# A change to a kernel

A Trainium2 kernel in raw Bass. Each change is traced through the code before it is run; then its result is given, and at the end why.

## The inputs

From the reference program:

~~~python
kernel_name = 'mk_flamingo_gated_d4_seqx_r8_5fb62d'
~~~

The reference program's inputs, by name, type and shape:

~~~text
x: float32 [4, 256, 256]
itok_BxS_13_99985: int32 [4, 256]
ctx_2048: float32 [4, 256, 256]
mask_Bx1xSxS_fk0: float32 [4, 1, 256, 256]
g_xattn: float32 [4]
g_ffn: float32 [4]
L0_ffn_gate_w: float32 [32, 256]
L0_ffn_Wg: float32 [32, 256, 96]
L0_ffn_Wu: float32 [32, 256, 96]
L0_ffn_Wd: float32 [32, 96, 256]
L0_ffn_cWg: float32 [16, 256, 128]
L0_ffn_cWu: float32 [16, 256, 128]
L0_ffn_cWd: float32 [16, 128, 256]
L1_xattn_Wq: float32 [256, 256]
L1_xattn_bq: float32 [256]
L1_xattn_Wkv: float32 [256, 512]
L1_xattn_bkv: float32 [512]
L1_xattn_Wp: float32 [256, 256]
L1_xattn_bp: float32 [256]
L1_ffn_gate_weight: float32 [128, 256]
L1_ffn_gate_up_proj: float32 [48, 192, 256]
L1_ffn_down_proj: float32 [48, 256, 96]
L1_ffn_old_to_new: int32 [128]
L2_xattn_Wq: float32 [256, 256]
L2_xattn_Wk: float32 [256, 256]
L2_xattn_Wv: float32 [256, 256]
L2_xattn_Wo: float32 [256, 256]
L2_xattn_gate: float32 [1, 32, 1, 1]
L2_ffn_gate_w: float32 [2, 256]
L2_ffn_w_gate: float32 [2, 1024, 256]
L2_ffn_w_up: float32 [2, 1024, 256]
L2_ffn_w_down: float32 [2, 256, 1024]
L3_ffn_w_gate: float32 [256, 8]
L3_ffn_w_gate_up: float32 [8, 256, 256]
L3_ffn_w_down: float32 [8, 128, 256]
L3_ffn_w_sh_gate_up: float32 [256, 1024]
L3_ffn_w_sh_down: float32 [512, 256]
~~~

## The kernel

This version passes the check below. Parts that the changes do not touch are left out, as marked.

~~~python
from contextlib import ExitStack
import numpy as np
import concourse.bass as bass
from concourse import mybir
F32 = mybir.dt.float32
F16 = mybir.dt.float16
I16 = mybir.dt.int16
I32 = mybir.dt.int32
ALU = mybir.AluOpType
ACT = mybir.ActivationFunctionType
AX = mybir.AxisListType
RMAX = bass.bass_isa.ReduceOp.max
P = 128
D = 256
KT = D // P
B, S = 4, 256
T = B * S
NT = T // P
HALF = 512
# ... lines 20 to 50 left out
HPG = 4
L2_HEADS, L2_DIM = 16, 16
L2_GROUPS = L2_HEADS // HPG
L2_UNITS = HPG * NT
L4_HEADS, L4_DIM = 32, 8
L4_GROUPS = L4_HEADS // HPG
L4_UNITS = HPG * B
AW_COLS = {"l2q": 0, "l2k": 256, "l2v": 512, "l2p": 768, "l4q": 1024, "l4k": 1280, "l4v": 1536, "l4o": 1792}
AWN = 2048
def build(nc, w_blocks, w_router, w_attn, x_in, ctxt, tok_ids, mask, g_all, l2_bias_rows, l2_bias_v,
          l4_gate, o2n_col, o2n_row, k_sel, k_rope, k_ident, k_ident16, k_tri, k_iota, out):
    ctx = ExitStack()
    with ctx:
        def sb(name, shape, dt=F32):
            return ctx.enter_context(nc.sbuf_tensor(name, shape, dt))
        def sem(name):
            return ctx.enter_context(nc.semaphore(name))
        s2_all = ctx.enter_context(nc.psum_tensor("s2_all", [P, 4, 512], F32))
        bank = [s2_all[:, i, :] for i in range(4)]
        s2 = [s2_all[:, 2 * i:2 * i + 2, :].rearrange("p a k -> p (a k)") for i in range(2)]
# ... lines 71 to 75 left out
        xt_hi = sb("xt_hi", [P, KT, T], F16)
        xt_lo = sb("xt_lo", [P, KT, T], F16)
        c_hi = sb("c_hi", [P, KT, T], F16)
        c_lo = sb("c_lo", [P, KT, T], F16)
# ... lines 80 to 87 left out
        cwt = sb("cwt", [P, T], F16)
        ffbuf = sb("ffbuf", [P, 3 * T])
        silu = ffbuf[:, 0:T].rearrange("p (s c) -> p s c", s=2)
        gated = ffbuf[:, T:2 * T].rearrange("p (s c) -> p s c", s=2)
        hid = ffbuf[:, 2 * T:3 * T].rearrange("p (s c) -> p s c", s=2)
        hid_hi = sb("hid_hi", [P, 2, HALF], F16)
        hid_lo = sb("hid_lo", [P, 2, HALF], F16)
        ident = sb("ident", [P, P])
        ident16 = sb("ident16", [P, P], F16)
        zeros16 = sb("zeros16", [P, HALF], F16)
# ... lines 98 to 112 left out
        small = sb("small", [P, 8, P])
        region = sb("region", [P, 6 * NT * D])
        R = NT * D
        ctxf = region[:, 0:R].rearrange("p (k t) -> p k t", k=KT)
        awf = region[:, R:3 * R].rearrange("p (k n) -> p k n", k=KT)
        rwf = region[:, 3 * R:3 * R + KT * ROUTER_COLS].rearrange("p (k n) -> p k n", k=KT)
        LGW = P + 8
        logits = region[:, 0:NT * LGW].rearrange("p (t e) -> p t e", t=NT)
        replaced = region[:, NT * LGW:2 * NT * LGW].rearrange("p (t e) -> p t e", t=NT)
        expo = region[:, 2 * NT * LGW:2 * NT * LGW + NT * P].rearrange("p (t e) -> p t e", t=NT)
        o = 2 * NT * LGW + NT * P
        old3 = region[:, o:o + NT * 3 * P // 2].bitcast(F16).rearrange("p (a t e) -> p a t e", a=3, t=NT)
        o += NT * 3 * P // 2
        old3t = region[:, o:o + 3 * T // 2].bitcast(F16).rearrange("p (a t) -> p a t", a=3)
        o += 3 * T // 2
        picks = region[:, o:o + NT * KEPT // 2].bitcast(F16).rearrange("p (t e) -> p t e", t=NT)
        o += NT * KEPT // 2
        keep = region[:, o:o + P]
        drop = region[:, o + P:o + 2 * P]
        o2n_r = region[:, o + 2 * P:o + 3 * P].bitcast(I32)
        o2n_c = region[:, o + 3 * P:o + 3 * P + 1].bitcast(I32)
        o2n_f = region[:, o + 3 * P + 1:o + 3 * P + 2]
        iota = region[:, o + 3 * P + 2:o + 3 * P + 2 + KEPT]
        o += 3 * P + 2 + KEPT
        o2n_map = region[:, o:o + KEPT // 2].bitcast(F16)
        o += KEPT // 2
        tri = region[:, o:o + P].bitcast(F16)
        o += P
        new_w = region[:, o:o + NT * KEPT].rearrange("p (t e) -> p t e", t=NT)
        q6 = region[:, 0:R]
        e6 = region[:, R:2 * R]
        ctx6 = region[:, 2 * R:3 * R]
        xq6 = region[:, 3 * R:3 * R + R // 2].bitcast(F16).rearrange("p (t d) -> p t d", t=NT)
        qn = region[:, 0:R].rearrange("p (t d) -> p t d", t=NT)
        kn = region[:, R:2 * R].rearrange("p (t d) -> p t d", t=NT)
        akn = region[:, 2 * R:3 * R].rearrange("p (t d) -> p t d", t=NT)
        tmp = region[:, 3 * R:4 * R].rearrange("p (t d) -> p t d", t=NT)
        vt = region[:, 2 * R:3 * R].rearrange("p (k t) -> p k t", k=KT)
        vint = region[:, 3 * R:3 * R + R // 2].bitcast(F16).rearrange("p (k t) -> p k t", k=KT)
        v16 = region[:, 4 * R:4 * R + R // 2].bitcast(F16).rearrange("p (t d) -> p t d", t=NT)
        vn = [region[:, (8 + n) * (R // 2):(9 + n) * (R // 2)].bitcast(F16).rearrange("p (t d) -> p t d", t=NT)
              for n in range(4)]
        on = xn
        bias_rows = sb("bias_rows", [P, 3, D])
        bias_v = sb("bias_v", [P, KT])
        rope = sb("rope", [P, 2, 2, L4_DIM])
        gate4 = sb("gate4", [P, L4_HEADS])
        ag = sb("ag", [P, 16 * T], F16)
        staging = [[ag[:, (3 * s + n) * T:(3 * s + n + 1) * T].rearrange("p (t h c) -> p t h c", t=NT, h=HPG)
                    for s in range(2)] for n in range(3)]
        turned = [[ag[:, (6 + 3 * s + n) * T:(7 + 3 * s + n) * T] for n in range(3)] for s in range(2)]
        v2_st = ag[:, 15 * T:16 * T].rearrange("p (s t c) -> p s t c", s=2, t=NT)
# ... lines 165 to 175 stand in the diff
                   for s in range(2)]
        block = ctx.enter_context(nc.Block())
        s_const = sem("s_const")
        s_map = sem("s_map")
        s_l2in = sem("s_l2in")
        s_l4in = sem("s_l4in")
        s_out = sem("s_out")
        s_setup = sem("s_setup")
        s_setup_act = sem("s_setup_act")
        s_v = sem("s_v")
        s_a = sem("s_a")
        s_gset = sem("s_gset")
        s_g = sem("s_g")
        ln_var = sem("ln_var")
        ln_std = sem("ln_std")
        ln_xn = sem("ln_xn")
        xt_ps = sem("xt_ps")
        xt_h = sem("xt_h")
        xt_l = sem("xt_l")
        w_land = [sem(f"w_land{j}") for j in range(RING)]
        w_split = sem("w_split")
        blk_done = sem("blk_done")
        s_gu = sem("s_gu")
        s_cw = sem("s_cw")
        s_silu = sem("s_silu")
        s_gated = sem("s_gated")
        s_hid = sem("s_hid")
        s_hh = sem("s_hh")
        s_hl = sem("s_hl")
        s_sel = sem("s_sel")
        s_logit = sem("s_logit")
        s_rexp_in = sem("s_rexp_in")
        s_rexp = sem("s_rexp")
        s_ws = sem("s_ws")
        s_cwt_ps = sem("s_cwt_ps")
        s_cwt = sem("s_cwt")
        m_old = sem("m_old")
        m_oldt = sem("m_oldt")
        m_oldc = sem("m_oldc")
        m_new = sem("m_new")
        m_pick = sem("m_pick")
        m_cum = sem("m_cum")
        a2_q = sem("a2_q")
        a2_k = sem("a2_k")
        a2_v = sem("a2_v")
        a2_qe = sem("a2_qe")
        a2_vt = sem("a2_vt")
        a2_vi = sem("a2_vi")
        a2_vtp = sem("a2_vtp")
# ... lines 225 to 252 left out
        def _(sp):
# ... lines 254 to 257 left out
            sp.dma_start(ident[:, :], k_ident).then_inc(s_const, 16)
# ... lines 259 to 280 left out
        def _(pool):
# ... lines 282 to 306 left out
            def attention2():
# ... lines 308 to 310 left out
                def stage(g, s, peeled):
                    c = bass.ds(g * 64, 64)
                    qv = qn[:, :, c].rearrange("p t (h d) -> p t h d", h=HPG)
                    kv = kn[:, :, c].rearrange("p t (h d) -> p t h d", h=HPG)
# ... lines 315 to 322 left out
                    nc.gpsimd.tensor_copy(scale_g[s], scales[:, :, :, bass.ds(g * HPG, HPG)])
# ... lines 324 to 329 left out
                with pool.Fori(1, L2_GROUPS // 2) as pair:
                    for s in range(2):
                        stage(pair * 2 + s, s, False)
            def attention4():
                pool.wait_ge(a4_ready, 1)
                for a_, v in enumerate((VS, 0.0, AVS, 0.0)):
                    m = nc.gpsimd.memset(v4_st[:, :, a_, :, :], v)
                m.then_inc(G[4, "free"], 1)
                pool.wait_ge(G[4, "free"], 1)
                def stage(g, s, peeled):
# ... lines 340 to 346 left out
                    for dst, src, hi, lo in st:
                        v = src[:, :, c].rearrange("p t (h d) -> p t h d", h=HPG)
# ... lines 349 to 352 left out
                    for dst, src, hi, lo in st:
                        v = src[:, :, c].rearrange("p t (h d) -> p t h d", h=HPG)
                        for o_ in lo:
                            nc.gpsimd.tensor_tensor(dst[:, :, :, o_:o_ + 8], v, dst[:, :, :, 0:8], ALU.subtract)
                    for a_, src in enumerate(vn):
                        m = nc.gpsimd.tensor_copy(
                            v4_st[:, s, a_, :, :].rearrange("p t (h c) -> p t h c", h=HPG)[:, :, :, 0:L4_DIM],
                            src[:, :, c].rearrange("p t (h d) -> p t h d", h=HPG))
# ... lines 361 to 363 left out
                with pool.Fori(1, L4_GROUPS // 2) as pair:
                    for s in range(2):
                        stage(pair * 2 + s, s, False)
            for l in range(NLAYERS):
# ... lines 368 to 373 left out
                if l == 6:
                    pool.wait_ge(f6_wmax, 1)
                    nc.gpsimd.partition_all_reduce(small[:, 1, 0:16], small[:, 0, 0:16], P, RMAX).then_inc(f6_all, 1)
        @block.tensor
        def _(pe):
            def mm3(outp, pairs, first=True, last=True):
                steps = [(a, c) for a, b, c, d in pairs] + [(a, d) for a, b, c, d in pairs] + \
                        [(b, c) for a, b, c, d in pairs]
                for n, (lhs, rhs) in enumerate(steps):
                    m = nc.tensor.matmul(outp, lhs, rhs, start=(first and n == 0),
                                         stop=(last and n == len(steps) - 1), skip_group_check=True)
                return m
            def transpose_xn(l):
                n = XT_ORDER.index(l)
                for b in range(4):
                    k, h = b // 2, b % 2
                    pe.wait_ge(ln_xn, l * NT + 4 * h + 4)
                    for j in range(4):
                        m = nc.tensor.transpose(bank[b][:, j * P:(j + 1) * P],
                                                xn[:, 4 * h + j, k * P:(k + 1) * P], ident[:, :])
# ... lines 394 to 411 left out
            def map_experts():
# ... lines 413 to 418 left out
                for i in range(NT):
                    t = slice(i * P, (i + 1) * P)
                    c = slice(i * KEPT, (i + 1) * KEPT)
# ... lines 422 to 426 left out
                for i in range(NT):
                    c = slice(i * KEPT, (i + 1) * KEPT)
# ... lines 429 to 432 left out
            def ffn(l):
                first, blocks = FFN[l]
                it0, it1 = first // RING, (first + blocks) // RING
                def gate_up(it, k, fresh):
# ... lines 437 to 441 left out
                    for a in range(2):
                        pairs = [(w_hi[:, s, (2 * a + kk) * P:(2 * a + kk + 1) * P],
                                  w_lo[:, s, (2 * a + kk) * P:(2 * a + kk + 1) * P],
                                  xt_hi[:, kk, h * HALF:(h + 1) * HALF],
                                  xt_lo[:, kk, h * HALF:(h + 1) * HALF]) for kk in range(KT)]
                        m = mm3(bank[2 * h + a][:, :], pairs)
                    m.then_inc(s_gu, 1)
                def combine(it, k):
# ... lines 450 to 453 left out
                    nc.tensor.matmul(bank[2 * h][:, :], w, cwt[:, h * HALF:(h + 1) * HALF],
                                     start=True, stop=True, skip_group_check=True).then_inc(s_cw, 1)
                def down(it, k):
                    s, h = k // 2, k % 2
                    pe.wait_ge(s_hl, it * UNITS + (k + 1))
                    for t in range(4):
                        i = 4 * h + t
                        pair = (hid_hi[:, h, t * P:(t + 1) * P], hid_lo[:, h, t * P:(t + 1) * P],
                                w_hi[:, s, 2 * D:3 * D], w_lo[:, s, 2 * D:3 * D])
                        m = mm3(bank[4 + i // 2][:, (i % 2) * D:(i % 2 + 1) * D], [pair], first=False, last=False)
                    m.then_inc(blk_done, 1)
                for b in range(4, 8):
                    nc.tensor.matmul(bank[b][:, :], zeros16[:, 0:P], zeros16[:, :], start=True, stop=True,
                                     skip_group_check=True)
# ... lines 468 to 493 left out
            def output_projection(l, name):
                parts = {2: L2_GROUPS, 4: 2 * L4_GROUPS}[l]
                pe.wait_ge(G[l, "free"], parts + 1)
                for b in range(4):
                    k, h = b // 2, b % 2
                    for j in range(4):
                        m = nc.tensor.transpose(bank[b][:, j * P:(j + 1) * P],
                                                on[:, 4 * h + j, k * P:(k + 1) * P], ident[:, :])
# ... lines 502 to 504 left out
            def attention2():
# ... lines 506 to 509 left out
                for b in range(4):
                    c, h = b // 2, b % 2
                    pairs = [(aw_hi[:, k, w0 + c * P:w0 + (c + 1) * P], aw_lo[:, k, w0 + c * P:w0 + (c + 1) * P],
                              c_hi[:, k, h * HALF:(h + 1) * HALF], c_lo[:, k, h * HALF:(h + 1) * HALF])
# ... lines 514 to 533 left out
                def scores(g, s, v):
                    r, i = 32 * (v // NT), v % NT
                    for h in range(2):
                        m = nc.tensor.matmul(bank[2 * (v % 2) + h][:, :], turned[s][0][r:r + 32, i * P:(i + 1) * P],
                                             turned[s][1][r:r + 32, h * HALF:(h + 1) * HALF], start=True, stop=True)
# ... lines 539 to 546 left out
                def values(g, s, v):
                    h, i = v // NT, v % NT
                    pe.wait_ge(*evacuated2(g, v))
                    for k in range(NT):
                        m = nc.tensor.matmul(bank[6][:, i * 64 + h * 16:i * 64 + (h + 1) * 16],
                                             p2_t[:, v % 2, k * P:(k + 1) * P], v2_st[:, s, k, h * 16:(h + 1) * 16],
                                             start=(k == 0), stop=(k == NT - 1), skip_group_check=True)
                    m.then_inc(G[2, "pv"], 1)
                def pair_of_groups(pair, first, last):
                    for s in range(2):
                        g, prev = pair * 2 + s, pair * 2 + (s - 1)
                        alone = first and s == 0
                        ends = last and s == 1
                        for v in range(L2_UNITS):
                            pe.wait_ge(G[2, "exp"], g * L2_UNITS + (v + 1))
                            if v + 2 < L2_UNITS:
                                scores(g, s, v + 2)
                            elif not ends:
                                if v + 2 == L2_UNITS:
                                    pe.wait_ge(G[2, "te"], g * 2 + 4)
                                scores(g + 1, 1 - s, v + 2 - L2_UNITS)
                            turn(g, v, alone)
                            if v == 1:
                                pe.wait_ge(G[2, "free"], g + 1)
                            if v:
                                values(g, s, v - 1)
                            elif not alone:
                                values(prev, 1 - s, L2_UNITS - 1)
                            if not ends and v in (8, 16):
                                turn_group(g + 1, 1 - s, v // 8 - 1)
                for n in range(2):
                    turn_group(0, 0, n)
                pe.wait_ge(G[2, "te"], 2)
                scores(0, 0, 0)
                scores(0, 0, 1)
                pair_of_groups(0, True, False)
                if L2_GROUPS > 4:
                    with pe.Fori(1, L2_GROUPS // 2 - 1) as pair:
                        pair_of_groups(pair, False, False)
                pair_of_groups(L2_GROUPS // 2 - 1, False, True)
                values(L2_GROUPS - 1, 1, L2_UNITS - 1)
                output_projection(2, "l2p")
            def attention4():
                project(x_tile, 0, "l4q", a4_p)
                project(x_tile, 4, "l4k", a4_p)
                pe.wait_ge(a4_ed, 1)
                project(x_tile, 0, "l4v", a4_p)
                pe.wait_ge(a4_e, 1)
                project(c_tile, 4, "l4k", a4_p)
                pe.wait_ge(a4_ed, 2)
                project(c_tile, 0, "l4v", a4_p)
                def turn_group(g, s, c, start):
                    if c == 0:
                        pe.wait_ge(G[4, "staged"], g + 1)
                    if start and c == 2:
                        pe.wait_ge(G[4, "te"], 1)
                    if not start:
                        pe.wait_ge(G[4, "te"], g * 3 + c)
                    for i in range(NT):
                        m = nc.tensor.transpose(bank16[7 - (c % 2 if start else 0)][:, i * P:(i + 1) * P],
                                                staging[c][s][:, i, :, :].rearrange("p h c -> p (h c)"),
# ... lines 608 to 644 stand in the diff
                    for s in range(2):
                        g, prev = pair * 2 + s, pair * 2 + (s - 1)
                        alone = first and s == 0
                        ends = last and s == 1
                        for u in range(L4_UNITS):
                            pe.wait_ge(G[4, "exp"], g * L4_UNITS + (u + 1))
                            if u + 2 < L4_UNITS:
                                scores(g, s, u + 2)
                            elif not ends:
                                scores(g + 1, 1 - s, u + 2 - L4_UNITS)
                            turn(g, u, alone)
                            if u == 1 and not alone:
                                pe.wait_ge(G[4, "free"], g * 2)
                            if u == 2:
                                pe.wait_ge(G[4, "free"], g * 2 + 1)
                            if u == L4_UNITS // 2 + 1 and not ends:
                                pe.wait_ge(G[4, "te"], g * 3 + 6)
                            if u:
                                values(g, s, u - 1)
                            elif not alone:
                                values(prev, 1 - s, L4_UNITS - 1)
                            if not ends and u in (2, 4, 6):
                                turn_group(g + 1, 1 - s, u // 2 - 1, False)
                for c in range(3):
                    turn_group(0, 0, c, True)
                pe.wait_ge(G[4, "te"], 3)
                scores(0, 0, 0)
                scores(0, 0, 1)
                pair_of_groups(0, True, False)
                with pe.Fori(1, L4_GROUPS // 2 - 1) as pair:
                    pair_of_groups(pair, False, False)
                pair_of_groups(L4_GROUPS // 2 - 1, False, True)
                values(L4_GROUPS - 1, 1, L4_UNITS - 1)
                output_projection(4, "l4o")
            def fp8_gemm():
                pe.wait_ge(f6_xq, 1)
                for k in range(KT):
                    for i in range(NT):
                        m = nc.tensor.transpose(bank16[k][:, i * P:(i + 1) * P], xq6[:, i, k * P:(k + 1) * P],
                                                ident16[:, :])
                m.then_inc(f6_tp, 1)
                pe.wait_ge(f6_tc, 1)
                pe.wait_ge(f6_wq, 1)
                for i in range(NT):
                    b = i // 2
                    for k in range(KT):
                        m = nc.tensor.matmul(bank[i][:, k * D:(k + 1) * D], xt_hi[:, k, i * P:(i + 1) * P],
                                             xt_lo[:, k, b * D:(b + 1) * D], start=True, stop=True,
                                             skip_group_check=True)
# ... lines 694 to 713 left out
        def _(act):
# ... lines 715 to 717 left out
            def transpose_xn(l):
                n = XT_ORDER.index(l)
                for b in range(4):
                    act.wait_ge(xt_ps, 4 * n + b + 1)
                    nc.scalar.activation(xt_hi[:, b // 2, (b % 2) * HALF:(b % 2 + 1) * HALF], bank[b][:, :],
                                         ACT.Copy, scale=XS).then_inc(xt_h, 1)
            def router(l):
# ... lines 725 to 727 left out
                nc.scalar.activation(expo[:, :, 0:ne], expo[:, :, 0:ne], ACT.Exp).then_inc(s_rexp, 1)
# ... lines 729 to 749 left out
            def output_projection(l):
                for b in range(4):
                    act.wait_ge(G[l, "ot"], b + 1)
                    k, c = b // 2, slice((b % 2) * HALF, (b % 2 + 1) * HALF)
                    nc.scalar.activation(xt_hi[:, k, c], bank[b][:, :], ACT.Identity,
                                         scale=small[:, 3, 64 + k:65 + k] if l == 2 else CS).then_inc(G[l, "oh"], 1)
            def attention2():
                for b in range(4):
                    act.wait_ge(a2_v, b + 1)
                    c, h = b // 2, b % 2
                    nc.scalar.activation(vt[:, c, h * HALF:(h + 1) * HALF], bank[b][:, :], ACT.Identity,
# ... lines 761 to 773 left out
                def pair_of_groups(pair, first, last):
                    for s in range(2):
                        g, prev = pair * 2 + s, pair * 2 + (s - 1)
                        alone = first and s == 0
                        ends = last and s == 1
                        for v in range(L2_UNITS):
# ... lines 780 to 783 left out
                            nc.scalar.activation(p2[:, v % 2, :], s2[v % 2], ACT.Exp,
                                                 bias=small[:, 1, s * L2_UNITS + v:s * L2_UNITS + v + 1],
                                                 scale=scale_g[s][:, 0, i, h:h + 1],
                                                 accum_out=small[:, 2, s * L2_UNITS + v:s * L2_UNITS + v + 1]
                                                 ).then_inc(G[2, "exp"], 1)
                            if v % 4 == 0 and v:
                                evacuate(g, v - 1)
                            elif v == 0 and not alone:
                                evacuate(prev, L2_UNITS - 1)
                            if not ends and v in (10, 18):
                                copy_group(g + 1, 1 - s, v // 8 - 1)
                for n in range(2):
                    copy_group(0, 0, n)
                pair_of_groups(0, True, False)
                if L2_GROUPS > 4:
                    with act.Fori(1, L2_GROUPS // 2 - 1) as pair:
                        pair_of_groups(pair, False, False)
                pair_of_groups(L2_GROUPS // 2 - 1, False, True)
                evacuate(L2_GROUPS - 1, L2_UNITS - 1)
                output_projection(2)
            def attention4():
                act.wait_ge(ln_xn, 4 * NT + 1)
                act.dma_start(mask_sb, mask).then_inc(a4_mask, 16)
                nc.scalar.activation(gate4[:, :], gate4[:, :], ACT.Tanh).then_inc(a4_gate, 1)
                def out(b0, dst, scale, n):
                    act.wait_ge(a4_p, n)
                    for b in range(4):
                        m = nc.scalar.activation(dst[:, 2 * b:2 * b + 2, :].rearrange("p t d -> p (t d)"),
                                                 bank[b0 + b][:, :], ACT.Copy, scale=scale)
                    m.then_inc(a4_e, 1)
                out(4, kn, XW, 2)
                out(0, vn[0], XW * VS, 3)
                out(4, akn, CW * KS, 4)
                out(0, vn[2], CW * AVS, 5)
                def copy_group(g, s, c, start):
                    act.wait_ge(G[4, "tp"], g * 3 + (c + 1))
                    nc.scalar.activation(turned[s][c], bank16[7 - (c % 2 if start else 0)][:, :],
                                         ACT.Copy).then_inc(G[4, "te"], 1)
                def evacuate(g, u, alone):
                    if not (alone and u < 2):
                        act.wait_ge(G[4, "pv"], g * L4_UNITS + (u - 1))
                    for a_ in range(2):
                        act.wait_ge(G[4, "pt"], g * (2 * L4_UNITS) + (2 * u + 1 + a_))
                        nc.scalar.activation(p4_hi[:, u % 2, a_ * HALF:(a_ + 1) * HALF], bank[4 + a_][:, :],
                                             ACT.Copy).then_inc(G[4, "ev_a"], 1)
                def pair_of_groups(pair, first, last):
                    for s in range(2):
                        g, prev = pair * 2 + s, pair * 2 + (s - 1)
                        alone = first and s == 0
                        ends = last and s == 1
                        for u in range(L4_UNITS):
                            act.wait_ge(G[4, "nb"], g * L4_UNITS + (u + 1))
# ... lines 836 to 846 stand in the diff
                            if u:
                                evacuate(g, u - 1, alone)
                            elif not alone:
                                evacuate(prev, L4_UNITS - 1, False)
                            if not ends and u in (3, 5, 7):
                                copy_group(g + 1, 1 - s, u // 2 - 1, False)
                for c in range(3):
                    copy_group(0, 0, c, True)
                pair_of_groups(0, True, False)
                with act.Fori(1, L4_GROUPS // 2 - 1) as pair:
                    pair_of_groups(pair, False, False)
                pair_of_groups(L4_GROUPS // 2 - 1, False, True)
                evacuate(L4_GROUPS - 1, L4_UNITS - 1, False)
                output_projection(4)
            def fp8_gemm():
                act.wait_ge(ln_xn, 6 * NT + 1)
                act.dma_start(ctx6.rearrange("p (k t) -> p k t", k=KT), ctxt).then_inc(f6_ctx, 16)
                act.wait_ge(f6_tp, 1)
                for k in range(KT):
                    m = nc.scalar.activation(xt_hi[:, k, :], bank16[k], ACT.Copy)
                m.then_inc(f6_tc, 1)
            act.wait_ge(s_const, 16 * LOADS)
            nc.scalar.activation(g_tanh[:, :], g_raw[:, :], ACT.Tanh).then_inc(s_setup_act, 1)
            nc.scalar.activation(c_hi[:, :, :], ctxf, ACT.Copy, scale=CS).then_inc(s_setup_act, 1)
            nc.scalar.activation(aw_hi[:, :, :], awf, ACT.Copy, scale=WS).then_inc(s_setup_act, 1)
            nc.scalar.activation(rw_hi[:, :, :], rwf, ACT.Copy, scale=WS).then_inc(s_setup_act, 1)
            for l in range(NLAYERS):
                norm(l)
                if l in FFN:
                    first, blocks = FFN[l]
                    act.dma_start(sel[:, 0:blocks * P], k_sel[:, first * P:(first + blocks) * P]).then_inc(s_sel, 16)
                if l == 3:
                    act.wait_ge(ln_xn, 3 * NT + 1)
                    act.dma_start(o2n_r, o2n_row.partition_broadcast(P)).then_inc(s_map, 16)
                    act.dma_start(o2n_c, o2n_col).then_inc(s_map, 16)
                    act.dma_start(iota, k_iota.partition_broadcast(P)).then_inc(s_map, 16)
                    act.dma_start(tri, k_tri).then_inc(s_map, 16)
                if l in XT_ORDER:
                    transpose_xn(l)
                if l in ROUTER:
                    router(l)
                if l == 3:
                    act.wait_ge(m_oldt, 1)
                    for a in range(3):
                        m = nc.scalar.activation(old3t[:, a, :], bank16[a], ACT.Copy)
                    m.then_inc(m_oldc, 1)
                if l in FFN:
                    ffn(l)
                if l == 2:
# ... lines 896 to 901 left out
        def _(dve):
# ... lines 903 to 919 left out
            def transpose_xn(l):
                n = XT_ORDER.index(l)
                for b in range(4):
                    c = slice((b % 2) * HALF, (b % 2 + 1) * HALF)
# ... lines 924 to 937 left out
            def router(l):
# ... lines 939 to 941 left out
                top8 = small[:, 0, 0:64].rearrange("p (t e) -> p t e", t=NT)
                total, inv = small[:, 1, 0:NT], small[:, 2, 0:NT]
# ... lines 944 to 989 left out
                if l == 1:
                    pair = weights[:, :, 0:32].rearrange("p t (c g) -> p t c g", g=2)
                    link(nc.vector.tensor_tensor(weights[:, :, 32:48], pair[:, :, :, 0], pair[:, :, :, 1], ALU.add))
# ... lines 993 to 995 left out
            def map_experts():
# ... lines 997 to 999 left out
                nc.vector.memset(small[:, 7, 0:1], 0.0).then_inc(m_old, 1)
# ... lines 1001 to 1038 left out
            def output_projection(l):
                for b in range(4):
                    k, c = b // 2, slice((b % 2) * HALF, (b % 2 + 1) * HALF)
                    dve.wait_ge(G[l, "oh"], b + 1)
                    nc.vector.scalar_tensor_tensor(out=xt_lo[:, k, c], in0=bank[b][:, :],
                                                   scalar=small[:, 3, 64 + k:65 + k] if l == 2 else CS,
# ... lines 1045 to 1059 left out
            def attention2():
# ... lines 1061 to 1075 left out
                sv, rv, svs = small[:, 3, 0:2], small[:, 3, 2:4], small[:, 3, 64:66]
# ... lines 1077 to 1087 left out
                for n, y in enumerate((qn, kn)):
                    heads = y.rearrange("p t (h d) -> p (t h) d", d=L2_DIM)
                    step, inv = small[:, 4 + n, :], small[:, 6, :]
# ... lines 1091 to 1100 left out
                link(nc.vector.tensor_scalar(small[:, 4, :], small[:, 4, :], 1.0 / KS, None, ALU.mult))
                nc.vector.tensor_scalar(small[:, 5, :], small[:, 4, :], -1.0, None, ALU.mult).then_inc(a2_ready, 1)
# ... lines 1103 to 1108 left out
                def maximum(g, s, v):
                    h, i, c = v // NT, v % NT, s * L2_UNITS + v
                    dve.wait_ge(G[2, "s"], g * L2_UNITS + (v + 1))
                    nc.vector.tensor_reduce(small[:, 0, c:c + 1], s2[v % 2], AX.X, ALU.max).then_inc(G[2, "chain"], 1)
                    dve.wait_ge(G[2, "chain"], g * L2_UNITS + (v + 1))
                    nc.vector.tensor_scalar(small[:, 1, c:c + 1], small[:, 0, c:c + 1], scale_g[s][:, 1, i, h:h + 1],
                                            float(np.log(255.0)), ALU.mult, ALU.add).then_inc(G[2, "nb"], 1)
                def normalise(g, s):
                    c = s * L2_UNITS
                    dve.wait_ge(G[2, "pv"], g * L2_UNITS + L2_UNITS)
                    nc.vector.reciprocal(small[:, 3, 0:L2_UNITS], small[:, 2, c:c + L2_UNITS]).then_inc(G[2, "sums"], 1)
                    dve.wait_ge(G[2, "sums"], g + 1)
                    inv = small[:, 3, 0:L2_UNITS].rearrange("p (h t) -> p t h", h=HPG)
                    nc.vector.tensor_tensor(on[:, :, bass.ds(g * 64, 64)].rearrange("p t (h d) -> p t h d", h=HPG),
                                            bank[6][:, :].rearrange("p (t h d) -> p t h d", t=NT, h=HPG),
                                            inv.unsqueeze(3).broadcast_to([P, NT, HPG, L2_DIM]), ALU.mult
                                            ).then_inc(G[2, "free"], 1)
                def pair_of_groups(pair, first, last):
                    for s in range(2):
                        g, prev = pair * 2 + s, pair * 2 + (s - 1)
# ... lines 1129 to 1141 left out
                if L2_GROUPS > 4:
                    with dve.Fori(1, L2_GROUPS // 2 - 1) as pair:
                        pair_of_groups(pair, False, False)
                pair_of_groups(L2_GROUPS // 2 - 1, False, True)
                normalise(L2_GROUPS - 1, 1)
                output_projection(2)
            def attention4():
                dve.wait_ge(a4_p, 1)
                isq = 1.0 / float(np.sqrt(L4_DIM))
                for b in range(4):
                    m = nc.vector.tensor_scalar(qn[:, 2 * b:2 * b + 2, :].rearrange("p t d -> p (t d)"), bank[b][:, :],
                                                XW * isq, None, ALU.mult)
                m.then_inc(a4_ed, 1)
                dve.wait_ge(a4_ed, 1)
                dve.wait_ge(a4_e, 1)
                def rotate(y):
                    for i in range(NT):
                        v = y[:, i, :].rearrange("p (h d) -> p h d", d=L4_DIM)
                        w = tmp[:, i, :].rearrange("p (h d) -> p h d", d=L4_DIM)
                        sin = rope[:, 1, i % 2, :].unsqueeze(1).broadcast_to([P, L4_HEADS, L4_DIM])
                        nc.vector.tensor_tensor(w[:, :, 0:4], v[:, :, 4:8], sin[:, :, 0:4], ALU.mult)
                        m = nc.vector.tensor_tensor(w[:, :, 4:8], v[:, :, 0:4], sin[:, :, 4:8], ALU.mult)
                    link(m)
                    for i in range(NT):
                        v = y[:, i, :].rearrange("p (h d) -> p h d", d=L4_DIM)
                        cos = rope[:, 0, i % 2, :].unsqueeze(1).broadcast_to([P, L4_HEADS, L4_DIM])
                        m = nc.vector.tensor_tensor(v, v, cos, ALU.mult)
                    link(m)
                    v = y.rearrange("p t (h d) -> p (t h) d", d=L4_DIM)
                    w = tmp.rearrange("p t (h d) -> p (t h) d", d=L4_DIM)
                    nc.vector.tensor_tensor(v[:, :, 0:4], v[:, :, 0:4], w[:, :, 0:4], ALU.subtract)
                    link(nc.vector.tensor_tensor(v[:, :, 4:8], v[:, :, 4:8], w[:, :, 4:8], ALU.add))
                def low(b0, hi, lo, scale, n):
                    dve.wait_ge(a4_e, n)
                    for b in range(4):
                        t = slice(2 * b, 2 * b + 2)
                        m = nc.vector.scalar_tensor_tensor(out=lo[:, t, :].rearrange("p t d -> p (t d)"),
                                                           in0=bank[b0 + b][:, :], scalar=scale,
                                                           in1=hi[:, t, :].rearrange("p t d -> p (t d)"),
                                                           op0=ALU.mult, op1=ALU.subtract)
                    return m
                low(0, vn[0], vn[1], XW * VS, 2).then_inc(a4_ed, 1)
                rotate(qn)
                rotate(kn)
                link(low(0, vn[2], vn[3], CW * AVS, 4))
                dve.wait_ge(a4_mask, 16)
                link(nc.vector.tensor_scalar(mask_sb, mask_sb, F32_MIN, None, ALU.max))
                dve.wait_ge(a4_gate, 1)
                nc.vector.memset(small[:, 7, 0:1], 0.0).then_inc(a4_ready, 1)
                def evacuate(g, u):
                    for a_ in range(2):
                        c = slice(a_ * HALF, (a_ + 1) * HALF)
                        dve.wait_ge(G[4, "ev_a"], g * (2 * L4_UNITS) + (2 * u + 1 + a_))
# ... lines 1195 to 1211 stand in the diff
                                            float(np.log(PS)), ALU.mult, ALU.add)
                    nc.vector.tensor_scalar(small[:, 1, c + 32:c + 34], small[:, 0, c + 32:c + 34], -1.0 / KS,
                                            float(np.log(PS)), ALU.mult, ALU.add).then_inc(G[4, "nb"], 1)
                def normalise(g, half):
                    def step(ins, n):
                        ins.then_inc(G[4, "sums"], 1)
                        dve.wait_ge(G[4, "sums"], g * 6 + (half * 3 + n))
                    tiles = NT // 2
                    o = bank[6 + half][:, 0:2 * tiles * HPG * VC].rearrange("p (t h c) -> p t h c", h=HPG, c=VC)
                    rs = small[:, 3, 32 * half:32 * half + 32].rearrange("p (t h) -> p t h", h=HPG)
                    t_o = tmp[:, half, :].rearrange("p (t h d) -> p t h d", h=HPG, d=L4_DIM)
                    dve.wait_ge(G[4, "pv"], g * L4_UNITS + (half + 1) * L4_UNITS // 2)
                    step(nc.vector.reciprocal(rs, o[:, :, :, L4_DIM]), 1)
                    gt = gate4[:, bass.ds(g * HPG, HPG)].unsqueeze(1).broadcast_to([P, tiles, HPG])
                    step(nc.vector.tensor_tensor(rs[:, tiles:, :], rs[:, tiles:, :], gt, ALU.mult), 2)
                    step(nc.vector.tensor_tensor(t_o, o[:, :, :, 0:L4_DIM],
                                                 rs.unsqueeze(3).broadcast_to([P, 2 * tiles, HPG, L4_DIM]), ALU.mult), 3)
                    nc.vector.tensor_tensor(on[:, half * tiles:(half + 1) * tiles, bass.ds(g * 32, 32)]
                                            .rearrange("p t (h d) -> p t h d", h=HPG),
                                            t_o[:, 0:tiles], t_o[:, tiles:], ALU.add).then_inc(G[4, "free"], 1)
                def pair_of_groups(pair, first, last):
                    for s in range(2):
                        g, prev = pair * 2 + s, pair * 2 + (s - 1)
                        alone = first and s == 0
                        ends = last and s == 1
                        for u in range(L4_UNITS):
                            if u + 1 < L4_UNITS:
                                maxima(g, s, u + 1)
                            elif not ends:
                                maxima(g + 1, 1 - s, 0)
                            if u == 1 and not alone:
                                normalise(prev, 1)
                            if u == L4_UNITS // 2 + 1:
                                normalise(g, 0)
                            if u:
                                evacuate(g, u - 1)
                            elif not alone:
                                evacuate(prev, L4_UNITS - 1)
                maxima(0, 0, 0)
                pair_of_groups(0, True, False)
                with dve.Fori(1, L4_GROUPS // 2 - 1) as pair:
                    pair_of_groups(pair, False, False)
                pair_of_groups(L4_GROUPS // 2 - 1, False, True)
                evacuate(L4_GROUPS - 1, L4_UNITS - 1)
                normalise(L4_GROUPS - 1, 1)
                output_projection(4)
            def fp8_gemm():
                q16, e16 = (v.rearrange("p (n c) -> p n c", c=P) for v in (q6, e6))
                wide = [P, 16, P]
                xmax, wmax, wall = small[:, 2, 0:16], small[:, 0, 0:16], small[:, 1, 0:16]
                inv, prod = small[:, 3, 0:16], small[:, 3, 64:96]
                def fp8(src, safe, dst):
                    link(nc.vector.reciprocal(inv, safe))
                    link(nc.vector.tensor_scalar(inv, inv, FP8_MAX, None, ALU.mult))
                    link(nc.vector.tensor_tensor(q16, src, inv.unsqueeze(2).broadcast_to(wide), ALU.mult))
# ... lines 1267 to 1291 left out
                for k in range(KT):
                    for i in range(NT):
                        for n in range(2):
                            c = slice(n * P, (n + 1) * P)
# ... lines 1296 to 1314 left out
            nc.vector.memset(small[:, :, :], 0.0).then_inc(s_setup, 1)
# ... lines 1316 to 1334 left out
            nc.vector.memset(small[:, 7, 0:1], 0.0).then_inc(ln_var, LAYERS + 1 - NLAYERS)
# ... lines 1336 to 1349 left out
def rope_tables():
    inv = 1.0 / 10000.0 ** (np.arange(0, L4_DIM, 2, dtype=np.float32) / L4_DIM)
    fr = np.outer(np.arange(S, dtype=np.float32), inv)
# ... lines 1353 to 1355 left out
def kernel(**inputs):
# ... lines 1357 to 1373 left out
    def flat_t(w):
        return w.reshape(-1, D).T
# ... lines 1376 to 1385 left out
    w_router = by_k(np.concatenate([a["L0_ffn_gate_w"].T, a["L1_ffn_gate_weight"].T, a["L2_ffn_gate_w"].T,
# ... lines 1387 to 1390 left out
    arrays = {
# ... lines 1392 to 1395 left out
        "ctxt": by_k(c.reshape(T, D).T),
        "tok_ids": a["itok_BxS_13_99985"].reshape(NT, P).T,
        "mask": a["mask_Bx1xSxS_fk0"].reshape(B, 2, P, S).transpose(2, 0, 1, 3),
        "g_all": np.stack([a["g_xattn"], a["g_ffn"]], axis=1).reshape(LAYERS),
        "l2_bias_rows": np.stack([a["L1_xattn_bq"], bkv[:D], a["L1_xattn_bp"]]).reshape(3 * D),
        "l2_bias_v": bkv[D:].reshape(2, P).T,
# ... lines 1402 to 1421 left out
    return np.ascontiguousarray(got.transpose(1, 0, 2)).reshape(B, S, D)
~~~

## The check

Each version is built for the chip and then run in the instruction-level simulator with its race detector on. The run must end, and the outputs must be finite and agree with the reference within bounds. A version can fail by a data race, a semaphore race, a deadlock, NaN or inf, wrong values, a read of memory that it has not written, or a refusal by the build. The simulator fills memory that was never written with NaN and refuses most reads of bytes that still belong to an earlier tile.

## Change 1, to the kernel above

~~~diff
--- before.py
+++ after.py
@@ -165,11 +165,11 @@
         p2 = ag[:, 12 * T:14 * T].bitcast(I16).rearrange("p (s k) -> p s k", s=2)
         p2_f = ag[:, 12 * T:14 * T].rearrange("p (s k) -> p s k", s=2)
         p2_t = xt_hi
-        p4 = ag[:, 12 * T:16 * T].bitcast(F32).rearrange("p (s a q k) -> p s a q k", s=2, a=2, q=2)
+        p4 = ag[:, 12 * T:16 * T].bitcast(F32).rearrange("p (s a h k) -> p s a h k", s=2, a=2, h=2)
         VC = L4_DIM + 1
         v4_st = sb("v4_st", [P, 2, 4, NT, HPG * VC], F16)
         mask_sb = ffbuf[:, 0:2 * T].rearrange("p (b q k) -> p b q k", b=B, q=2)
-        masked = ffbuf[:, 2 * T:3 * T].rearrange("p (s q k) -> p s q k", s=2, q=2)
+        masked = ffbuf[:, 2 * T:3 * T].rearrange("p (s h k) -> p s h k", s=2, h=2)
         p4_hi, p4_lo = xt_hi, xt_lo
         scales = small[:, 4:6, :].rearrange("p a (t h) -> p a t h", t=NT)
         scale_g = [small[:, 6, s * 64:(s + 1) * 64].rearrange("p (a t h) -> p a t h", a=2, t=NT)
@@ -608,37 +608,39 @@
                                                 ident16[:, :])
                     m.then_inc(G[4, "tp"], 1)
                 def scores(g, s, u):
-                    b, h = u // HPG, u % HPG
-                    r = 32 * h
+                    i, pair = u // 2, u % 2
+                    b = i // 2
                     q_t, k_t, ak_t = turned[s]
                     for a_, kk in enumerate((k_t, ak_t)):
-                        for q in range(2):
-                            m = nc.tensor.matmul(bank[2 * (u % 2) + a_][:, q * S:(q + 1) * S],
-                                                 q_t[r:r + 32, (2 * b + q) * P:(2 * b + q + 1) * P],
-                                                 kk[r:r + 32, b * S:(b + 1) * S], start=True, stop=True,
-                                                 skip_group_check=True)
+                        for h in range(2):
+                            r = 32 * (2 * pair + h)
+                            m = nc.tensor.matmul(bank[2 * (u % 2) + h][:, a_ * S:(a_ + 1) * S],
+                                                 q_t[r:r + 32, i * P:(i + 1) * P], kk[r:r + 32, b * S:(b + 1) * S],
+                                                 start=True, stop=True, skip_group_check=True)
                     m.then_inc(G[4, "s"], 1)
                 def turn(g, u, alone):
                     for a_ in range(2):
                         if not (alone and u == 0):
                             pe.wait_ge(G[4, "ev_v"], g * (2 * L4_UNITS) + (2 * u - 1 + a_))
                         for k in range(2):
-                            for q in range(2):
-                                m = nc.tensor.transpose(bank[4 + a_][:, k * S + q * P:k * S + (q + 1) * P],
-                                                        p4[:, u % 2, a_, q, k * P:(k + 1) * P], ident[:, :])
+                            for h in range(2):
+                                m = nc.tensor.transpose(bank[4 + a_][:, k * S + h * P:k * S + (h + 1) * P],
+                                                        p4[:, u % 2, a_, h, k * P:(k + 1) * P], ident[:, :])
                         m.then_inc(G[4, "pt"], 1)
                 def values(g, s, u):
-                    b, h = u // HPG, u % HPG
+                    i, pair = u // 2, u % 2
+                    b = i // 2
                     pe.wait_ge(G[4, "ev_v"], g * (2 * L4_UNITS) + (2 * u + 2))
                     for a_ in range(2):
-                        for q in range(2):
-                            c = ((2 * a_ + b % 2) * 2 + q) * HPG * VC + h * VC
+                        for h in range(2):
+                            head = 2 * pair + h
+                            v = slice(head * VC, (head + 1) * VC)
+                            c = ((NT // 2 * a_ + i % (NT // 2)) * HPG + head) * VC
                             pairs = []
                             for k in range(2):
-                                w = a_ * HALF + k * S + q * P
+                                w = a_ * HALF + k * S + h * P
                                 pairs.append((p4_hi[:, u % 2, w:w + P], p4_lo[:, u % 2, w:w + P],
-                                              v4_st[:, s, 2 * a_, 2 * b + k, h * VC:(h + 1) * VC],
-                                              v4_st[:, s, 2 * a_ + 1, 2 * b + k, h * VC:(h + 1) * VC]))
+                                              v4_st[:, s, 2 * a_, 2 * b + k, v], v4_st[:, s, 2 * a_ + 1, 2 * b + k, v]))
                             m = mm3(bank[6 + b // 2][:, c:c + VC], pairs)
                     m.then_inc(G[4, "pv"], 1)
                 def pair_of_groups(pair, first, last):
@@ -836,11 +838,11 @@
                             if not (alone and u < 2):
                                 act.wait_ge(G[4, "pt"], g * (2 * L4_UNITS) + (2 * u - 2))
                             for a_ in range(2):
-                                for q in range(2):
-                                    c = s * 64 + a_ * 32 + 2 * u + q
-                                    src = (masked[:, u % 2, q, :] if a_ == 0
-                                           else bank[2 * (u % 2) + 1][:, q * S:(q + 1) * S])
-                                    m = nc.scalar.activation(p4[:, u % 2, a_, q, :], src, ACT.Exp,
+                                for h in range(2):
+                                    c = s * 64 + a_ * 32 + 2 * u + h
+                                    src = (masked[:, u % 2, h, :] if a_ == 0
+                                           else bank[2 * (u % 2) + h][:, S:2 * S])
+                                    m = nc.scalar.activation(p4[:, u % 2, a_, h, :], src, ACT.Exp,
                                                              bias=small[:, 1, c:c + 1],
                                                              scale=1.0 if a_ == 0 else 1.0 / KS)
                             m.then_inc(G[4, "exp"], 1)
@@ -1195,17 +1197,17 @@
                         nc.vector.tensor_tensor(p4_lo[:, u % 2, c], bank[4 + a_][:, :], p4_hi[:, u % 2, c],
                                                 ALU.subtract).then_inc(G[4, "ev_v"], 1)
                 def maxima(g, s, u):
-                    b, c = u // HPG, s * 64 + 2 * u
+                    b, q, c = u // 4, u // 2 % 2, s * 64 + 2 * u
                     dve.wait_ge(G[4, "s"], g * L4_UNITS + (u + 1))
                     nc.vector.tensor_reduce(small[:, 0, c + 32:c + 34],
-                                            bank[2 * (u % 2) + 1][:, :].rearrange("p (q k) -> p q k", q=2),
+                                            s2_all[:, 2 * (u % 2):2 * (u % 2) + 2, S:2 * S],
                                             AX.X, ALU.max)
-                    for q in range(2):
-                        m = nc.vector.tensor_tensor_reduce(out=masked[:, u % 2, q, :],
-                                                           in0=bank[2 * (u % 2)][:, q * S:(q + 1) * S],
+                    for h in range(2):
+                        m = nc.vector.tensor_tensor_reduce(out=masked[:, u % 2, h, :],
+                                                           in0=bank[2 * (u % 2) + h][:, 0:S],
                                                            in1=mask_sb[:, b, q, :], scale=1.0, scalar=F32_MIN,
                                                            op0=ALU.add, op1=ALU.max,
-                                                           accum_out=small[:, 0, c + q:c + q + 1])
+                                                           accum_out=small[:, 0, c + h:c + h + 1])
                     m.then_inc(G[4, "chain"], 1)
                     dve.wait_ge(G[4, "chain"], g * L4_UNITS + (u + 1))
                     nc.vector.tensor_scalar(small[:, 1, c:c + 2], small[:, 0, c:c + 2], -1.0,
~~~

### Trace

1. Hunks in order.
- Views: `p4` and `masked` rename axis `q` to `h`. Sizes are unchanged.
- PE `scores`: a unit becomes one query tile `i` and two heads. The bank is now chosen by `h` and the half-bank by `a_`.
- PE `turn`: rename only.
- PE `values`: new `head`, `v`, `c` and `w` indices; banks 6 and 7, `p4_hi`/`p4_lo`, `v4_st`.
- ACT exp: the a_=1 source becomes `bank[2 * (u % 2) + h][:, S:2 * S]`.
- DVE `maxima`: the reduce runs over two banks through `s2_all`, and masked scores come from `bank[2 * (u % 2) + h][:, 0:S]` with mask row `[b, q]`. No semaphore count or increment changes.

2. View sizes. `ag[:, 12*T:16*T]` is 4096 fp16, which is 2048 fp32 = 2·2·2·256. `masked` is 1024 = 2·2·256. Both fit the new axis names exactly.

3. Unit decoding. L4_UNITS = HPG·B = 16.
- PE uses i = u//2, pair = u%2, b = i//2. u=0: i=0, heads 0,1, b=0. u=1: i=0, heads 2,3. u=7: i=3, heads 2,3, b=1. u=15: i=7, heads 2,3, b=3.
- Each of the 8 tiles × 4 heads occurs once.
- DVE uses b = u//4, q = u//2 % 2. u=7: b=1, q=1, tile 2b+q=3. u=15: b=3, q=1, tile 7. It agrees with PE in every case, so the mask rows match the query tile.

4. `scores` operands. `q_t[r:r+32, i*P:(i+1)*P]` is [32,128] and `kk[r:r+32, b*S:(b+1)*S]` is [32,256]; the output is [128,256] fp32, 1 KiB. Column `a_*S` is 0 or 256, so two outputs fill a 2 KiB bank without crossing it. Row starts are 32·(2·pair+h), one of 0, 32, 64, 96, and both operands share the start. Staging gives 32 rows per head, as in the removed `r = 32 * h`.

5. Can two row tiles now meet in one PSUM bank? The order is a_=0: h=0, h=1; then a_=1: h=0, h=1. The row tile is 2·(u%2)+h and the bank is also 2·(u%2)+h. For u=0, tile 0 writes bank 0 and tile 1 writes bank 1; for u=1, tiles 2 and 3 write banks 2 and 3. Every bank gets only its own row tile, including u=15 to the next group's u=0. The Trainium skill's PSUM page warns that different row tiles may not access one bank at once; this assignment never does that. The question closes by arithmetic.

6. Does one increment on the last matmul cover four matmuls on two row tiles? `m.then_inc(G[4, "s"], 1)` sits on a_=1, h=1. The skill's TensorE page states that matmuls complete in program order even when they overlap across tiles, and calls a single increment on the last one sound. Both banks are complete when "s" rises.

7. Written bits. The a_=1 matmul with `start=True` clears bits over its bank after the a_=0 matmul there has finished writing. Only bits clear, not data, and neither group accumulates further. The values in 0:S survive.

8. First trips. PE issues `scores(0,0,0)` into banks 0,1 and `scores(0,0,1)` into banks 2,3 after te ≥ 3, so all three `turned[0]` parts exist. DVE `maxima(0,0,0)` waits s ≥ 1 and reads banks 0,1. Then nb becomes 1, ACT passes `wait_ge(nb, 1)`, reads `masked` slot 0 and banks 0,1 columns 256:512, and raises exp to 1. PE then waits exp ≥ 1 before `scores(0,0,2)` refills banks 0,1. The DVE reads are covered too: chain rises on the second `tensor_tensor_reduce`, the chain wait precedes nb, and nb precedes exp.

9. Do DVE and ACT touch one bank together? During ACT's exp(u), DVE may run `maxima(u+1)`, on the other bank pair. `maxima(u+2)` needs s ≥ u+3, which needs scores(u+2), which needs exp ≥ u+1. The formerly separate a_ banks are now both read by ACT, but both reads lie inside the same unit window. PE's scores(u+1) is on the other pair as well. At u=15, `scores(g+1, 1-s, 1)` follows exp(15) and goes to banks 2,3, the same chain. No pair is left unordered.

10. `masked` slot reuse. `maxima(u+2)` writes slot u%2, gated by the same s → exp chain, after exp(u) has read it. Each of its two halves is written (h=0,1) before ACT reads it.

11. `maxima` operand legality. `s2_all[:, 2*(u%2):2*(u%2)+2, S:2*S]` is [P,2,256] with a bank step of 512 elements; for u=1 it is banks 2,3. X reduces the last axis to [P,2], matching `small[:, 0, c+32:c+34]`. `s2` already spans two banks for a VectorE reduce in `attention2`, and `u` is a Python integer here. `tensor_tensor_reduce` takes one PSUM input and one SBUF input, within the limit of one PSUM tensor.

12. Column pairing. Maxima land at c+h for masked and c+32+h for the other, c = s·64+2u. ACT reads `small[:, 1, s*64 + a_*32 + 2*u + h]`. At s=1, u=15, h=1: 95 and 127 on both sides. The a_=1 scale 1/KS matches `-1.0 / KS` on columns c+32:c+34, and a_=0 matches -1.0. Head h's maximum therefore shifts head h's scores.

13. `turn` and `values`. `turn` places p4[a_, h, k] at k·S+h·P of bank 4+a_; evacuation puts that at a_·HALF. `values` reads `w = a_ * HALF + k * S + h * P`, the same place: a_=1,k=1,h=1 gives 896, ending at 1024, inside T. `v4_st[..., 2*b+k, v]` has v = head·9..+9, at most 36 = HPG·VC.

14. Output column. c = ((4·a_ + i%4)·4 + head)·9. For u=7, a_=0, h=1: i=3, head=3, c=135. For u=15, a_=1, h=1: i=7, (4+3)·4+3=31, c=279, ending at 288. `normalise` views 0:2·4·4·9=288 as (t h c), with t<4 for a_=0 and t≥4 gated; tile i%4 of half b//2 goes to `on[half*4 + t]`, which is i. It matches.

15. Does the half boundary move? Half 0 needs b in 0,1, thus u 0..7, eight units; `normalise(g,0)` waits pv ≥ g·16+8. Half 1 is u 8..15, and pv ≥ g·16+16. Bank 6 is first rewritten by values(g+1, 0), issued at u=1 after `wait_ge(free, g*2)`; bank 7 is guarded at values(8) by the "free" wait at u==2. Both bounds still fit the unit order.

16. Weighing. Any use of these views in the left-out lines is not visible; the printed producers and consumers agree. The riskiest new access is the four-matmul `scores` unit alternating row tiles between banks. It is closed by bank index equal to row-tile index, and by in-order matmul completion. Arithmetic per element is unchanged, only regrouped. The forecast is that the version should pass.

Verdict before the run: it passes the check (chance of passing: 93 in 100).

### Result

The version passed the check.

## Why change 1 passed

A near version failed with a data race:

~~~text
PsumBankConflict: PSUM bank conflict (core 0): PE WRITE(s2_all) and the earlier PE WRITE(s2_all) both use PSUM bank 0, partitions 0-31, and nothing orders them: the earlier instruction is PE instruction #7329 and engine PE is only synchronized with PE instructions through #7328. PSUM collision: two Tensor Engine matmuls from different row tiles (stationary operands at SBUF partitions 0 and 32, tiling mode 32x128) write the same PSUM bank quadrant (partitions 0-127 and 0-127) without ordering. The PE array runs different row tiles of one tiling mode concurrently; on trn2 this is NRT error 1004 (PSUM_COLLISION) at 4 or more fp32 columns per matmul and silently wrong sums at 1-2 columns.
[cut]
~~~

From that version to this one:

~~~diff
--- before.py
+++ after.py
@@ -612,10 +612,10 @@
                     b = i // 2
                     q_t, k_t, ak_t = turned[s]
-                    for a_, h in ((0, 0), (1, 1), (0, 1), (1, 0)):
-                        r = 32 * (2 * pair + h)
-                        m = nc.tensor.matmul(bank[2 * (u % 2) + a_][:, h * S:(h + 1) * S],
-                                             q_t[r:r + 32, i * P:(i + 1) * P],
-                                             (k_t, ak_t)[a_][r:r + 32, b * S:(b + 1) * S], start=True, stop=True,
-                                             skip_group_check=True)
+                    for a_, kk in enumerate((k_t, ak_t)):
+                        for h in range(2):
+                            r = 32 * (2 * pair + h)
+                            m = nc.tensor.matmul(bank[2 * (u % 2) + h][:, a_ * S:(a_ + 1) * S],
+                                                 q_t[r:r + 32, i * P:(i + 1) * P], kk[r:r + 32, b * S:(b + 1) * S],
+                                                 start=True, stop=True, skip_group_check=True)
                     m.then_inc(G[4, "s"], 1)
                 def turn(g, u, alone):
@@ -842,5 +842,5 @@
                                     c = s * 64 + a_ * 32 + 2 * u + h
                                     src = (masked[:, u % 2, h, :] if a_ == 0
-                                           else bank[2 * (u % 2) + 1][:, h * S:(h + 1) * S])
+                                           else bank[2 * (u % 2) + h][:, S:2 * S])
                                     m = nc.scalar.activation(p4[:, u % 2, a_, h, :], src, ACT.Exp,
                                                              bias=small[:, 1, c:c + 1],
@@ -1201,9 +1201,9 @@
                     dve.wait_ge(G[4, "s"], g * L4_UNITS + (u + 1))
                     nc.vector.tensor_reduce(small[:, 0, c + 32:c + 34],
-                                            bank[2 * (u % 2) + 1][:, :].rearrange("p (h k) -> p h k", h=2),
+                                            s2_all[:, 2 * (u % 2):2 * (u % 2) + 2, S:2 * S],
                                             AX.X, ALU.max)
                     for h in range(2):
                         m = nc.vector.tensor_tensor_reduce(out=masked[:, u % 2, h, :],
-                                                           in0=bank[2 * (u % 2)][:, h * S:(h + 1) * S],
+                                                           in0=bank[2 * (u % 2) + h][:, 0:S],
                                                            in1=mask_sb[:, b, q, :], scale=1.0, scalar=F32_MIN,
                                                            op0=ALU.add, op1=ALU.max,
~~~

The easiest place to break was `scores`. A unit now holds two heads, so its four matmuls use two row tiles, `r = 32 * (2 * pair + h)`. The output `bank[2 * (u % 2) + h]` takes its bank from the same `h`, so within a unit each bank receives one row tile only; `a_` picks just the half, `a_ * S`.

The near version chose the bank by `a_` and the half by `h`. With `pair` 0 and `u` even, (0, 0) wrote bank 0 from partition 0 and (0, 1) wrote bank 0 from partition 32. The intervening (1, 1) went to bank 1 and ordered nothing. The message names bank 0, stationary partitions 0 and 32, and earlier instruction #7329; these two matmuls are the likely pair.

The deciding rule is that different row tiles of one tiling mode must not write one PSUM bank quadrant unordered. Both the message and the Trainium skill's PSUM page state it. The kernel before the change used one `h` per unit. Refilling a bank two units later waits on `G[4, "exp"]`, which follows all DVE and ACT reads of the unit.

The readers moved with the layout: the reduce reads `s2_all[:, 2 * (u % 2):2 * (u % 2) + 2, S:2 * S]`, the masked scores read `0:S`, and ACT reads `S:2 * S` of bank `h`.

The trace in hindsight. The forecast was right. Step 5 decided it, matching row tile to bank; steps 8 and 9 closed bank reuse through "s", "nb" and "exp". One false detail: step 15 pairs "values(g+1, 0)" with "`wait_ge(free, g*2)`". That trip waits for (g+1)*2 = 2g+2, which is the Pool's 1, plus 2g from earlier groups, plus 1 from half 0 of group g. The conclusion on bank 6 stands. The clean run bears out step 11 on the two-bank reduce for the build and simulator; no chip run is shown. Step 4 inferred the 32-row head layout from the removed line.

To carry over. When a change puts several 32-row matmuls of one tiling mode from different row tiles into one unit, list row tile against PSUM bank quadrant for each matmul, and check that no bank quadrant receives two row tiles without a wait or an explicit drain between them; alternating the issue order is no substitute.
